# Chunked softmax (max, exp, mask per 512 columns), layer norm folded into the Relu activation, and a reordered prologue and hand-over between layers in a two-layer GAT kernel

A Trainium2 kernel in raw Bass, reviewed for correctness before it was run.

## The reference

~~~python
import numpy as np
import jax
import jax.numpy as jnp
def _softmax(x, axis=-1):
    return jax.nn.softmax(x, axis=axis)
def _gelu(x):
    return jax.nn.gelu(x, approximate=True)
def _silu(x):
    return jax.nn.silu(x)
def _sigmoid(x):
    return jax.nn.sigmoid(x)
def _layernorm(x, axis=-1, eps=1e-05):
    m = jnp.mean(x, axis=axis, keepdims=True)
    v = jnp.var(x, axis=axis, keepdims=True)
    return (x - m) / jnp.sqrt(v + eps)
def _scatter_add(tgt, idx, src, axis=0):
    return tgt.at[idx].add(src)
def _segment_sum(src, seg, n):
    return jax.ops.segment_sum(src, seg, n)
kernel_name = 'mk_adj_preln_d1_adj_r2_e1ec0a'
def setup_inputs(seed: int=0):
    np.random.seed(seed)
    _w = jnp.asarray
    def _rec_inputs():
        import jax
        import jax.numpy as jnp
        _gk = jax.random.key(seed)
        x = -0.0002928 + 1 * jax.random.normal(jax.random.fold_in(_gk, 1), (2048, 256), jnp.float32)
        _a = jax.random.bernoulli(jax.random.fold_in(_gk, 2), 0.00390625, (2048, 2048))
        _a = jnp.logical_or(_a, jnp.swapaxes(_a, -1, -2))
        _a = jnp.logical_or(_a, jnp.eye(2048, dtype=bool))
        _af = _a.astype(jnp.float32)
        adj = _af
        return (x, adj)
    x, adj = _rec_inputs()
    def _L0_gnn_setup():
        import jax, jax.numpy as jnp
        import numpy as np
        N = 4096
        D = 256
        L = 2
        NEG_SLOPE = 0.01
        def _gat_layer(x, W, adj):
            proj = x @ W
            Wh, Ws = jnp.split(proj, 2, axis=-1)
            scores = Wh @ Ws.T
            a = jax.nn.softmax(scores, axis=-1) * adj
            out = a @ Wh
            out = out + x
            return jax.nn.leaky_relu(out, NEG_SLOPE)
        key = jax.random.key(seed)
        k1, k2, k3 = jax.random.split(key, 3)
        inputs = jax.random.normal(k1, (N, D), dtype=jnp.float32)
        adj = jax.random.randint(k2, (N, N), 0, 2).astype(jnp.float32)
        W_stack = jax.random.normal(k3, (L, D, 2 * D), dtype=jnp.float32) * (1.0 / np.sqrt(D))
        return {'inputs': inputs, 'adj': adj, 'W_stack': W_stack}
    _L0_gnn_all = _L0_gnn_setup()
    _L0_gnn_in = {k: v for k, v in _L0_gnn_all.items() if k in ('W_stack',)}
    del _L0_gnn_all
    return {'x': x, 'adj': adj, 'L0_gnn_W_stack': _L0_gnn_in['W_stack']}
def reference(x, adj, L0_gnn_W_stack):
    import jax
    import jax.numpy as jnp
    def _L0_gnn_ref(inputs, adj, W_stack):
        import jax, jax.numpy as jnp
        import numpy as np
        N = 4096
        D = 256
        L = 2
        NEG_SLOPE = 0.01
        def _gat_layer(x, W, adj):
            proj = x @ W
            Wh, Ws = jnp.split(proj, 2, axis=-1)
            scores = Wh @ Ws.T
            a = jax.nn.softmax(scores, axis=-1) * adj
            out = a @ Wh
            out = out + x
            return jax.nn.leaky_relu(out, NEG_SLOPE)
        x = inputs
        for l in range(W_stack.shape[0]):
            x = _gat_layer(x, W_stack[l], adj)
        return x
    h = jnp.maximum(_layernorm(x, axis=-1), 0.0)
    x = x + _L0_gnn_ref(h, adj, L0_gnn_W_stack)
    return x
_drawn_inputs = setup_inputs
def setup_inputs(seed=0):
    import zlib
    import numpy as np
    out = dict(_drawn_inputs(seed))
    spreads = {}
    factors = {}
    for name, (base, spread) in spreads.items():
        noise = np.random.default_rng([zlib.crc32(name.encode()), seed]).standard_normal(out[name].shape)
        drawn = base * np.exp(spread * noise) if base else spread * noise
        out[name] = jnp.asarray(drawn.astype(out[name].dtype))
    for name, factor in factors.items():
        out[name] = (out[name] * factor).astype(out[name].dtype)
    return out
~~~

## The kernel before

This version passed the check below.

~~~python
import concourse.bass as bass
from concourse import mybir
from contextlib import ExitStack
P = 128
N, D, LAYERS = 2048, 256, 2
TILES = N // P
KD = D // P
BANK = 512
CHUNKS = N // BANK
TPC = BANK // P
HI, LO = 0, 1
PASSES = ((HI, HI), (HI, LO), (LO, HI))
EPS = 1e-05
SLOPE = 0.01
F32 = mybir.dt.float32
F32R = mybir.dt.float32r
ALU = mybir.AluOpType
ACT = mybir.ActivationFunctionType
AX = mybir.AxisListType
def gat_kernel(nc, x, adj, weights, out):
    ctx = ExitStack()
    with ctx:
        def sb(name, shape, dt=F32):
            return ctx.enter_context(nc.sbuf_tensor(name, shape, dt))
        def sem(name):
            return ctx.enter_context(nc.semaphore(name))
        hT = sb("hT", [P, 2, KD, N], F32R)
        wsT = sb("wsT", [P, 2, KD, N], F32R)
        wh_nat = sb("wh_nat", [P, TILES, 2, D], F32R)
        h_nat = sb("h_nat", [P, TILES, D])
        adj_sb = sb("adj_sb", [P, 2, N])
        probs = sb("probs", [P, 2, N])
        pT = sb("pT", [P, 2, TILES, P], F32R)
        wh_tile = sb("wh_tile", [P, 2, 2, KD, P], F32R)
        w_raw = sb("w_raw", [P, KD, 2 * D])
        w_hl = sb("w_hl", [P, 2, KD, 2 * D], F32R)
        h_new = sb("h_new", [P, 2, D])
        z = sb("z", [P, D])
        x_tile = sb("x_tile", [P, 2, D])
        ident = sb("ident", [P, P])
        ident_r = sb("ident_r", [P, P], F32R)
        negmax = sb("negmax", [P, 1])
        rowsum = sb("rowsum", [P, 2, 1])
        rinv = sb("rinv", [P, 1])
        stats = sb("stats", [P, CHUNKS, TPC, 6])
        meanvar = sb("meanvar", [P, CHUNKS, TPC, 2])
        var_eps = sb("var_eps", [P, CHUNKS, TPC])
        std0 = sb("std0", [P, CHUNKS, TPC])
        std_inv0 = sb("std_inv0", [P, CHUNKS, TPC])
        quot = sb("quot", [P, CHUNKS, TPC])
        std = sb("std", [P, CHUNKS, TPC])
        rstd = sb("rstd", [P, CHUNKS, TPC])
        ps = ctx.enter_context(nc.psum_tensor("ps", [P, 8, BANK], F32))
        scores = ps[:, 0:CHUNKS, :].rearrange("p c n -> p (c n)")
        def tbank(q):
            return ps[:, CHUNKS + q % 2, :]
        def prod(par):
            return ps[:, CHUNKS + 2 + par, 0:D]
        def hTbank(par):
            return ps[:, CHUNKS + 2 + par, D:2 * D]
        def pair_bank(u):
            return ps[:, CHUNKS + 2 + u % 2, :].rearrange("p (k n) -> p k n", k=KD)
        def bits(ap):
            return ap.bitcast(F32)
        x_in = [sem(f"x_in{c}") for c in range(CHUNKS)]
        w_in = [sem(f"w_in{n}") for n in range(LAYERS)]
        adj_in = [sem(f"adj_in{b}") for b in range(2)]
        xt_in = [sem(f"xt_in{b}") for b in range(2)]
        stored = [sem(f"stored{b}") for b in range(2)]
        ident_done = sem("ident_done")
        identr_done = sem("identr_done")
        stats_done = sem("stats_done")
        aggr_done = sem("aggr_done")
        vareps_done = sem("vareps_done")
        sqrt_done = sem("sqrt_done")
        newton_done = sem("newton_done")
        centred_done = sem("centred_done")
        ln_ready = sem("ln_ready")
        pair_done = sem("pair_done")
        pair_hi = sem("pair_hi")
        pair_lo = sem("pair_lo")
        w_hi = sem("w_hi")
        w_lo = sem("w_lo")
        hT_done = sem("hT_done")
        hT_hi = sem("hT_hi")
        hT_lo = sem("hT_lo")
        saved = sem("saved")
        proj_done = sem("proj_done")
        proj_hi = sem("proj_hi")
        proj_lo = sem("proj_lo")
        nat_done = sem("nat_done")
        nat_out = sem("nat_out")
        tile_ready = sem("tile_ready")
        scores_done = sem("scores_done")
        max_done = sem("max_done")
        exp_done = sem("exp_done")
        mask_done = sem("mask_done")
        tr_done = sem("tr_done")
        pT_hi = sem("pT_hi")
        pT_lo = sem("pT_lo")
        prod_done = sem("prod_done")
        rinv_done = sem("rinv_done")
        z_done = sem("z_done")
        leaky_done = sem("leaky_done")
        h_ready = sem("h_ready")
        block = ctx.enter_context(nc.Block())
        def two(eng, first, last, step):
            with eng.Fori(first, last, 2) as i:
                step(i, 0)
                step(i + 1, 1)
        @block.sync
        def _(sp):
            for c in range(CHUNKS):
                sp.dma_start(h_nat[:, TPC * c:TPC * (c + 1), :],
                             x[BANK * c:BANK * (c + 1), :].rearrange("(t p) d -> p t d", p=P)).then_inc(x_in[c], 16)
            sp.dma_start(w_raw[:, :, :], weights[0].rearrange("(k p) n -> p k n", p=P)).then_inc(w_in[0], 16)
            def load_adj(i, par):
                sp.dma_start(adj_sb[:, par, :], adj[bass.ds(i * P, P), :]).then_inc(adj_in[par], 16)
            load_adj(0, 0)
            load_adj(1, 1)
            sp.wait_ge(w_lo, 1)
            sp.dma_start(w_raw[:, :, :], weights[1].rearrange("(k p) n -> p k n", p=P)).then_inc(w_in[1], 16)
            def next_adj(layer, i, par):
                sp.wait_ge(mask_done, layer * TILES + i - 1)
                load_adj(i, par)
            two(sp, 2, TILES - 1, lambda i, par: next_adj(0, i, par))
            def load_x(i, par):
                sp.dma_start(x_tile[:, par, :], x[bass.ds(i * P, P), :]).then_inc(xt_in[par], 16)
            def store(i, par):
                sp.wait_ge(h_ready, TILES + i + 1)
                sp.dma_start(out[bass.ds(i * P, P), :], h_new[:, par, :]).then_inc(stored[par], 16)
            load_x(0, 0)
            load_x(1, 1)
            next_adj(1, 0, 0)
            next_adj(1, 1, 1)
            next_adj(1, 2, 0)
            next_adj(1, 3, 1)
            store(0, 0)
            load_x(2, 0)
            def step(i, par):
                next_adj(1, i, par)
                store(i - 3, 1 - par)
                load_x(i - 1, 1 - par)
            two(sp, 4, TILES - 1, step)
            store(TILES - 3, 1)
            load_x(TILES - 1, 1)
            store(TILES - 2, 0)
            store(TILES - 1, 1)
            for b in range(2):
                sp.wait_ge(stored[b], 16 * (TILES // 2))
        @block.gpsimd
        def _(pool):
            nc.gpsimd.memset(ident[:, :], 0.0).then_inc(ident_done, 1)
            pool.wait_ge(ident_done, 1)
            nc.gpsimd.affine_select(out=ident[:, :], in_=ident[:, :], compare_op=ALU.not_equal, fill=1.0,
                                    base=0, pattern=[[-1, P]], channel_multiplier=1).then_inc(ident_done, 1)
            def save_h(i, par):
                pool.wait_ge(h_ready, i + 1)
                nc.gpsimd.tensor_copy(h_nat[:, bass.ds(i, 1), :].rearrange("p a d -> p (a d)"),
                                      h_new[:, par, :]).then_inc(saved, 1)
            def take_tile(layer, i, par):
                if not (layer == 0 and isinstance(i, int) and i < 2):
                    pool.wait_ge(scores_done, layer * TILES + i - 1)
                nc.gpsimd.tensor_copy(
                    wh_tile[:, par, :, :, :].rearrange("p h k n -> p (h k) n"),
                    hT[:, :, :, bass.ds(i * P, P)].rearrange("p h k n -> p (h k) n")).then_inc(tile_ready, 1)
            for layer in range(LAYERS):
                pool.wait_ge(proj_lo, 4 * CHUNKS * (layer + 1))
                take_tile(layer, 0, 0)
                take_tile(layer, 1, 1)
                if layer == 0:
                    def step(i, par):
                        take_tile(0, i, par)
                        save_h(i - 2, par)
                    two(pool, 2, TILES - 1, step)
                    save_h(TILES - 2, 0)
                    save_h(TILES - 1, 1)
                else:
                    two(pool, 2, TILES - 1, lambda i, par: take_tile(1, i, par))
        @block.tensor
        def _(pe):
            def transpose_pair(u):
                pe.wait_ge(ln_ready, 2 * u + 2)
                if u >= 2:
                    pe.wait_ge(pair_lo, u - 1)
                for t in range(2):
                    for k in range(KD):
                        last = nc.tensor.transpose(pair_bank(u)[:, k, t * P:(t + 1) * P],
                                                   h_nat[:, 2 * u + t, k * P:(k + 1) * P], ident[:, :])
                last.then_inc(pair_done, 1)
            def transpose_h(i, par):
                pe.wait_ge(h_ready, i + 1)
                for k in range(KD):
                    last = nc.tensor.transpose(hTbank(par)[:, k * P:(k + 1) * P],
                                               h_new[:, par, k * P:(k + 1) * P], ident[:, :])
                last.then_inc(hT_done, 1)
            def proj_bank(layer, c, b):
                if b == 0:
                    if layer:
                        pe.wait_ge(hT_lo, TPC * (c + 1))
                    else:
                        pe.wait_ge(pair_lo, TPC // 2 * (c + 1))
                    if c == 0:
                        pe.wait_ge(w_lo, layer + 1)
                        if layer:
                            pe.wait_ge(exp_done, TILES * layer)
                if c > 0:
                    pe.wait_ge(proj_lo, 4 * (CHUNKS * layer + c - 1) + b + 1)
                m = (b + KD) % (2 * KD)
                n = 0
                for k in range(KD):
                    for wh, mh in PASSES:
                        last = nc.tensor.matmul(ps[:, b, :], w_hl[:, wh, k, m * P:(m + 1) * P],
                                                hT[:, mh, k, c * BANK:(c + 1) * BANK],
                                                start=(n == 0), stop=(n == KD * len(PASSES) - 1))
                        n += 1
                last.then_inc(proj_done, 1)
            def nat(layer, i):
                pe.wait_ge(proj_lo, 4 * (CHUNKS * layer + i // TPC + 1))
                if i >= 2:
                    pe.wait_ge(nat_out, TILES * layer + i - 1)
                elif layer:
                    pe.wait_ge(pT_lo, 4 * TILES * layer)
                dst = tbank(i).bitcast(F32R)
                for n, (half, k) in enumerate(((HI, 0), (HI, 1), (LO, 0), (LO, 1))):
                    last = nc.tensor.transpose(dst[:, n * P:(n + 1) * P], hT[:, half, k, i * P:(i + 1) * P],
                                               ident_r[:, :])
                last.then_inc(nat_done, 1)
            def project(layer, c, between=lambda b: None):
                for b in range(4):
                    proj_bank(layer, c, b)
                    if c and b:
                        nat(layer, TPC * (c - 1) + b - 1)
                    between(b)
                if c:
                    nat(layer, TPC * c - 1)
            def score_chunk(layer, i, par, q):
                if q == 0:
                    pe.wait_ge(tile_ready, TILES * layer + i + 1)
                    if not (isinstance(i, int) and i == 0):
                        pe.wait_ge(exp_done, TILES * layer + i)
                if isinstance(i, int) and i == 0:
                    pe.wait_ge(proj_lo, 4 * (CHUNKS * (layer + 1) - 1) + max(q + 1, 2 if q == CHUNKS - 1 else 0))
                n = 0
                for k in range(KD):
                    for sh, mh in PASSES:
                        last = nc.tensor.matmul(ps[:, q, :], wh_tile[:, par, sh, k, :],
                                                wsT[:, mh, k, q * BANK:(q + 1) * BANK],
                                                start=(n == 0), stop=(n == KD * len(PASSES) - 1))
                        n += 1
                if q == CHUNKS - 1:
                    last.then_inc(scores_done, 1)
            def transpose_group(layer, i, par, q):
                g = TILES * layer + i
                if q == 0:
                    pe.wait_ge(mask_done, g + 1)
                if isinstance(i, int) and i == 0 and q < 2:
                    pe.wait_ge(nat_out, (layer + 1) * TILES)
                else:
                    pe.wait_ge(pT_lo, 4 * g + q - 1)
                for t in range(TPC):
                    j = q * TPC + t
                    last = nc.tensor.transpose(tbank(q)[:, t * P:(t + 1) * P],
                                               probs[:, par, j * P:(j + 1) * P], ident[:, :])
                last.then_inc(tr_done, 1)
            def product_quarter(layer, i, par, q):
                g = TILES * layer + i
                pe.wait_ge(pT_lo, 4 * g + q + 1)
                if q == 0:
                    if not (isinstance(i, int) and i < 2):
                        pe.wait_ge(h_ready, g - 1)
                        if layer == 0:
                            pe.wait_ge(hT_lo, i - 1)
                    elif layer:
                        pe.wait_ge(hT_lo, TILES)
                for t in range(TPC):
                    j = q * TPC + t
                    for n, (sh, mh) in enumerate(PASSES):
                        last = nc.tensor.matmul(prod(par), pT[:, sh, j, :], wh_nat[:, j, mh, :],
                                                start=(j == 0 and n == 0),
                                                stop=(j == TILES - 1 and n == len(PASSES) - 1))
                if q == CHUNKS - 1:
                    last.then_inc(prod_done, 1)
            def cycle(layer, i, par, head, with_hT=True):
                head(0)
                head(1)
                transpose_group(layer, i - 1, 1 - par, 0)
                head(2)
                if with_hT:
                    transpose_h(i - 2, par)
                transpose_group(layer, i - 1, 1 - par, 1)
                head(3)
                transpose_group(layer, i - 1, 1 - par, 2)
                product_quarter(layer, i - 1, 1 - par, 0)
                transpose_group(layer, i - 1, 1 - par, 3)
                for q in range(1, CHUNKS):
                    product_quarter(layer, i - 1, 1 - par, q)
            pe.wait_ge(ident_done, 2)
            pe.wait_ge(identr_done, 1)
            transpose_pair(0)
            transpose_pair(1)
            for c in range(CHUNKS):
                def next_pairs(b):
                    if c + 1 < CHUNKS and b in (1, 2):
                        transpose_pair(2 * (c + 1) + b - 1)
                project(0, c, next_pairs)
            for layer in range(LAYERS):
                score_chunk(layer, 0, 0, 0)
                score_chunk(layer, 0, 0, 1)
                nat(layer, TILES - 4)
                nat(layer, TILES - 3)
                score_chunk(layer, 0, 0, 2)
                nat(layer, TILES - 2)
                score_chunk(layer, 0, 0, 3)
                nat(layer, TILES - 1)
                cycle(layer, 1, 1, lambda q: score_chunk(layer, 1, 1, q), with_hT=False)
                two(pe, 2, TILES - 1,
                    lambda i, par: cycle(layer, i, par, lambda q: score_chunk(layer, i, par, q), with_hT=layer == 0))
                if layer + 1 < LAYERS:
                    cycle(layer, TILES, 0, lambda q: proj_bank(layer + 1, 0, q))
                    project(layer + 1, 1, lambda b: transpose_h(TILES - 1, 1) if b == 1 else None)
                    for c in range(2, CHUNKS):
                        project(layer + 1, c)
                else:
                    cycle(layer, TILES, 0, lambda q: None, with_hT=False)
        @block.scalar
        def _(act):
            def copy(dst, src):
                return nc.scalar.activation(dst, src, ACT.Copy)
            def split_w(layer):
                act.wait_ge(w_in[layer], 16)
                if layer:
                    act.wait_ge(proj_done, 4 * CHUNKS)
                copy(w_hl[:, HI, :, :], w_raw[:, :, :]).then_inc(w_hi, 1)
            def hi_pair(u):
                act.wait_ge(pair_done, u + 1)
                copy(hT[:, HI, :, 2 * u * P:2 * (u + 1) * P], pair_bank(u)).then_inc(pair_hi, 1)
            def hi_hT(i, par):
                act.wait_ge(hT_done, i + 1)
                copy(hT[:, HI, :, bass.ds(i * P, P)],
                     hTbank(par).rearrange("p (k n) -> p k n", k=KD)).then_inc(hT_hi, 1)
            def hi_proj(layer, c, b):
                act.wait_ge(proj_done, 4 * (CHUNKS * layer + c) + (b + 1 if b < 2 else 4))
                dst = wsT if b < KD else hT
                copy(dst[:, HI, b % KD, c * BANK:(c + 1) * BANK], ps[:, b, :]).then_inc(proj_hi, 1)
            def nat(layer, i):
                act.wait_ge(nat_done, TILES * layer + i + 1)
                copy(wh_nat[:, i, :, :].rearrange("p h d -> p (h d)"), tbank(i)).then_inc(nat_out, 1)
            def project(layer, c, between=lambda b: None):
                for b in range(4):
                    if b < KD:
                        hi_proj(layer, c, b)
                    if c and b:
                        nat(layer, TPC * (c - 1) + b - 1)
                    between(b)
                hi_proj(layer, c, 2)
                hi_proj(layer, c, 3)
                if c:
                    nat(layer, TPC * c - 1)
            def exps(layer, i, par):
                act.wait_ge(max_done, TILES * layer + i + 1)
                nc.scalar.activation(probs[:, par, :], scores, ACT.Exp, bias=negmax[:, :],
                                     accum_out=rowsum[:, par, :]).then_inc(exp_done, 1)
            def hi_pT(layer, i, q):
                g = TILES * layer + i
                act.wait_ge(tr_done, 4 * g + q + 1)
                if q == 0 and not (layer == 0 and isinstance(i, int) and i == 0):
                    act.wait_ge(prod_done, g)
                copy(pT[:, HI, q * TPC:(q + 1) * TPC, :].rearrange("p j n -> p (j n)"), tbank(q)).then_inc(pT_hi, 1)
            def cycle(layer, i, par, with_hT=True, with_scores=True):
                hi_pT(layer, i - 1, 0)
                if with_hT:
                    hi_hT(i - 2, par)
                hi_pT(layer, i - 1, 1)
                hi_pT(layer, i - 1, 2)
                hi_pT(layer, i - 1, 3)
                if with_scores:
                    exps(layer, i, par)
            def norm(c):
                act.wait_ge(vareps_done, c + 1)
                nc.scalar.activation(std0[:, c, :], var_eps[:, c, :], ACT.Sqrt).then_inc(sqrt_done, 1)
            def relu(c):
                for i in range(TPC * c, TPC * (c + 1)):
                    act.wait_ge(centred_done, i + 1)
                    nc.scalar.activation(h_nat[:, i, :], h_nat[:, i, :], ACT.Relu, scale=2.0).then_inc(ln_ready, 1)
            norm(0)
            split_w(0)
            relu(0)
            norm(1)
            hi_pair(0)
            hi_pair(1)
            relu(1)
            for c in range(CHUNKS):
                def next_pairs(b):
                    if c + 2 < CHUNKS and b == 0:
                        norm(c + 2)
                    if c + 1 < CHUNKS and b in (1, 2):
                        hi_pair(2 * (c + 1) + b - 1)
                    if c + 2 < CHUNKS and b == 3:
                        relu(c + 2)
                project(0, c, next_pairs)
            for layer in range(LAYERS):
                for i in range(TILES - 4, TILES):
                    nat(layer, i)
                exps(layer, 0, 0)
                cycle(layer, 1, 1, with_hT=False)
                two(act, 2, TILES - 1, lambda i, par: cycle(layer, i, par, with_hT=layer == 0))
                if layer + 1 < LAYERS:
                    split_w(layer + 1)
                    hi_proj(layer + 1, 0, 0)
                    hi_proj(layer + 1, 0, 1)
                    hi_pT(layer, TILES - 1, 0)
                    hi_hT(TILES - 2, 0)
                    hi_pT(layer, TILES - 1, 1)
                    hi_proj(layer + 1, 0, 2)
                    hi_proj(layer + 1, 0, 3)
                    hi_pT(layer, TILES - 1, 2)
                    hi_pT(layer, TILES - 1, 3)
                    project(layer + 1, 1, lambda b: hi_hT(TILES - 1, 1) if b == 1 else None)
                    for c in range(2, CHUNKS):
                        project(layer + 1, c)
                else:
                    cycle(layer, TILES, 0, with_hT=False, with_scores=False)
        @block.vector
        def _(dve):
            def rest(dst, src, hi):
                return nc.vector.tensor_tensor(dst, src, bits(hi), ALU.subtract)
            def split_w(layer):
                dve.wait_ge(w_hi, layer + 1)
                rest(w_hl[:, LO, :, :].rearrange("p k n -> p (k n)"), w_raw[:, :, :].rearrange("p k n -> p (k n)"),
                     w_hl[:, HI, :, :].rearrange("p k n -> p (k n)")).then_inc(w_lo, 1)
            def lo_pair(u):
                dve.wait_ge(pair_hi, u + 1)
                cols = slice(2 * u * P, 2 * (u + 1) * P)
                rest(hT[:, LO, :, cols], pair_bank(u), hT[:, HI, :, cols]).then_inc(pair_lo, 1)
            def lo_hT(i, par):
                dve.wait_ge(hT_hi, i + 1)
                rest(hT[:, LO, :, bass.ds(i * P, P)], hTbank(par).rearrange("p (k n) -> p k n", k=KD),
                     hT[:, HI, :, bass.ds(i * P, P)]).then_inc(hT_lo, 1)
            def lo_proj(layer, c, b):
                dve.wait_ge(proj_hi, 4 * (CHUNKS * layer + c) + b + 1)
                dst = wsT if b < KD else hT
                cols = slice(c * BANK, (c + 1) * BANK)
                rest(dst[:, LO, b % KD, cols], ps[:, b, :], dst[:, HI, b % KD, cols]).then_inc(proj_lo, 1)
            def project(layer, c, between=lambda b: None):
                for b in range(4):
                    if b < KD:
                        lo_proj(layer, c, b)
                    between(b)
                lo_proj(layer, c, 2)
                lo_proj(layer, c, 3)
            def maxima(layer, i):
                dve.wait_ge(scores_done, TILES * layer + i + 1)
                nc.vector.tensor_reduce(negmax[:, :], scores, AX.X, ALU.max, negate=True).then_inc(max_done, 1)
            def mask(layer, i, par):
                g = TILES * layer + i
                dve.wait_ge(exp_done, g + 1)
                dve.wait_ge(adj_in[par], 8 * (g - par) + 16)
                nc.vector.tensor_tensor(probs[:, par, :], probs[:, par, :], adj_sb[:, par, :],
                                        ALU.mult).then_inc(mask_done, 1)
            def lo_pT(layer, i, q):
                dve.wait_ge(pT_hi, 4 * (TILES * layer + i) + q + 1)
                js = slice(q * TPC, (q + 1) * TPC)
                rest(pT[:, LO, js, :].rearrange("p j n -> p (j n)"), tbank(q),
                     pT[:, HI, js, :].rearrange("p j n -> p (j n)")).then_inc(pT_lo, 1)
            def tail(layer, i, par):
                g = TILES * layer + i
                nc.vector.reciprocal(rinv[:, :], rowsum[:, par, :]).then_inc(rinv_done, 1)
                dve.wait_ge(rinv_done, g + 1)
                dve.wait_ge(prod_done, g + 1)
                nc.vector.scalar_tensor_tensor(
                    out=z[:, :], in0=prod(par), scalar=rinv[:, :],
                    in1=h_nat[:, bass.ds(i, 1), :].rearrange("p a d -> p (a d)"),
                    op0=ALU.mult, op1=ALU.add).then_inc(z_done, 1)
                dve.wait_ge(z_done, g + 1)
                early = isinstance(i, int) and i < 2
                if layer == 0:
                    if not early:
                        dve.wait_ge(hT_done, i - 1)
                        dve.wait_ge(saved, i - 1)
                elif early:
                    dve.wait_ge(hT_done, TILES)
                    dve.wait_ge(saved, TILES)
                else:
                    dve.wait_ge(stored[par], 8 * (i - par))
                ins = nc.vector.scalar_tensor_tensor(out=h_new[:, par, :], in0=z[:, :], scalar=SLOPE, in1=z[:, :],
                                                     op0=ALU.mult, op1=ALU.max)
                if layer + 1 < LAYERS:
                    ins.then_inc(h_ready, 1)
                else:
                    ins.then_inc(leaky_done, 1)
                    dve.wait_ge(leaky_done, i + 1)
                    dve.wait_ge(xt_in[par], 8 * (i - par) + 16)
                    nc.vector.tensor_tensor(h_new[:, par, :], h_new[:, par, :], x_tile[:, par, :],
                                            ALU.add).then_inc(h_ready, 1)
            def cycle(layer, i, par, with_tail=True, with_scores=True):
                if with_tail:
                    tail(layer, i - 2, par)
                lo_pT(layer, i - 1, 0)
                if with_tail and layer == 0:
                    lo_hT(i - 2, par)
                lo_pT(layer, i - 1, 1)
                if with_scores:
                    maxima(layer, i)
                lo_pT(layer, i - 1, 2)
                lo_pT(layer, i - 1, 3)
                if with_scores:
                    mask(layer, i, par)
            dve.wait_ge(ident_done, 2)
            nc.vector.tensor_copy(ident_r[:, :], ident[:, :]).then_inc(identr_done, 1)
            def norm(c):
                dve.wait_ge(x_in[c], 16)
                for t in range(TPC):
                    nc.vector.bn_stats(stats[:, c, t, :], h_nat[:, TPC * c + t, :]).then_inc(stats_done, 1)
                for t in range(TPC):
                    dve.wait_ge(stats_done, TPC * c + t + 1)
                    nc.vector.bn_aggr(meanvar[:, c, t, :], stats[:, c, t, :]).then_inc(aggr_done, 1)
                dve.wait_ge(aggr_done, TPC * (c + 1))
                nc.vector.tensor_scalar_add(var_eps[:, c, :], meanvar[:, c, :, 1], EPS).then_inc(vareps_done, 1)
            def centre(c):
                dve.wait_ge(sqrt_done, c + 1)
                nc.vector.reciprocal(std_inv0[:, c, :], std0[:, c, :]).then_inc(newton_done, 1)
                dve.wait_ge(newton_done, 4 * c + 1)
                nc.vector.tensor_tensor(quot[:, c, :], var_eps[:, c, :], std_inv0[:, c, :],
                                        ALU.mult).then_inc(newton_done, 1)
                dve.wait_ge(newton_done, 4 * c + 2)
                nc.vector.tensor_tensor(std[:, c, :], std0[:, c, :], quot[:, c, :], ALU.add).then_inc(newton_done, 1)
                dve.wait_ge(newton_done, 4 * c + 3)
                nc.vector.reciprocal(rstd[:, c, :], std[:, c, :]).then_inc(newton_done, 1)
                dve.wait_ge(newton_done, 4 * c + 4)
                for t in range(TPC):
                    i = TPC * c + t
                    nc.vector.tensor_scalar(h_nat[:, i, :], h_nat[:, i, :], meanvar[:, c, t, 0:1], rstd[:, c, t:t + 1],
                                            ALU.subtract, ALU.mult).then_inc(centred_done, 1)
            norm(0)
            norm(1)
            centre(0)
            split_w(0)
            centre(1)
            lo_pair(0)
            lo_pair(1)
            for c in range(CHUNKS):
                def next_pairs(b):
                    if c + 2 < CHUNKS and b == 0:
                        norm(c + 2)
                    if c + 1 < CHUNKS and b in (1, 2):
                        lo_pair(2 * (c + 1) + b - 1)
                    if c + 2 < CHUNKS and b == 2:
                        centre(c + 2)
                project(0, c, next_pairs)
            for layer in range(LAYERS):
                maxima(layer, 0)
                mask(layer, 0, 0)
                cycle(layer, 1, 1, with_tail=False)
                cycle(layer, 2, 0)
                cycle(layer, 3, 1)
                two(dve, 4, TILES - 1, lambda i, par: cycle(layer, i, par))
                if layer + 1 < LAYERS:
                    split_w(layer + 1)
                    tail(layer, TILES - 2, 0)
                    lo_proj(layer + 1, 0, 0)
                    lo_proj(layer + 1, 0, 1)
                    lo_pT(layer, TILES - 1, 0)
                    lo_hT(TILES - 2, 0)
                    lo_pT(layer, TILES - 1, 1)
                    lo_proj(layer + 1, 0, 2)
                    lo_proj(layer + 1, 0, 3)
                    lo_pT(layer, TILES - 1, 2)
                    lo_pT(layer, TILES - 1, 3)
                    tail(layer, TILES - 1, 1)
                    project(layer + 1, 1, lambda b: lo_hT(TILES - 1, 1) if b == 1 else None)
                    for c in range(2, CHUNKS):
                        project(layer + 1, c)
                else:
                    cycle(layer, TILES, 0, with_scores=False)
                    tail(layer, TILES - 1, 1)
def kernel(x, adj, L0_gnn_W_stack):
    import numpy as np
    import concourse.bacc as bacc
    from concourse.bass_utils import run_bass_kernel_spmd
    nc = bacc.Bacc("TRN2", target_bir_lowering=False, num_devices=1)
    arrays = {"x": np.ascontiguousarray(x), "adj": np.ascontiguousarray(adj),
              "weights": np.ascontiguousarray(L0_gnn_W_stack)}
    aps = [nc.dram_tensor(n, a.shape, mybir.dt.from_np(a.dtype), kind="ExternalInput").ap()
           for n, a in arrays.items()]
    out = nc.dram_tensor("out", (N, D), F32, kind="ExternalOutput").ap()
    gat_kernel(nc, *aps, out)
    result = run_bass_kernel_spmd(nc, [arrays], core_ids=[0])
    return result.results[0]["out"]
~~~

## The change

The change splits each row tile's softmax into four 512-column chunks, so that PE, ACT and DVE hand scores, exponentials and masked probabilities to each other bank by bank instead of a whole tile at a time. Chunk maxima and chunk sums go to `chunkmax` and `chunksum`, and `norms` combines the sums into a double-buffered `rinv`. Layer norm becomes one ACT Relu per tile with per-partition `scale=rstd` and `bias=shift`, which removes the DVE centring pass. The first weight load, `split_w(0)` and the norm/root/affine steps are moved so that the first projection starts sooner, and the first `take_tile` calls and `split_w(1)` are moved earlier as well.

~~~diff
--- before.py
+++ after.py
@@ -39,20 +39,22 @@
         x_tile = sb("x_tile", [P, 2, D])
         ident = sb("ident", [P, P])
         ident_r = sb("ident_r", [P, P], F32R)
         negmax = sb("negmax", [P, 1])
-        rowsum = sb("rowsum", [P, 2, 1])
-        rinv = sb("rinv", [P, 1])
+        chunkmax = sb("chunkmax", [P, CHUNKS])
+        chunksum = sb("chunksum", [P, 2, CHUNKS])
+        rowsum = sb("rowsum", [P, 1])
+        rinv = sb("rinv", [P, 2, 1])
         stats = sb("stats", [P, CHUNKS, TPC, 6])
         meanvar = sb("meanvar", [P, CHUNKS, TPC, 2])
         var_eps = sb("var_eps", [P, CHUNKS, TPC])
         std0 = sb("std0", [P, CHUNKS, TPC])
         std_inv0 = sb("std_inv0", [P, CHUNKS, TPC])
         quot = sb("quot", [P, CHUNKS, TPC])
         std = sb("std", [P, CHUNKS, TPC])
         rstd = sb("rstd", [P, CHUNKS, TPC])
+        shift = sb("shift", [P, CHUNKS, TPC])
         ps = ctx.enter_context(nc.psum_tensor("ps", [P, 8, BANK], F32))
-        scores = ps[:, 0:CHUNKS, :].rearrange("p c n -> p (c n)")
         def tbank(q):
             return ps[:, CHUNKS + q % 2, :]
         def prod(par):
             return ps[:, CHUNKS + 2 + par, 0:D]
@@ -73,9 +75,9 @@
         aggr_done = sem("aggr_done")
         vareps_done = sem("vareps_done")
         sqrt_done = sem("sqrt_done")
         newton_done = sem("newton_done")
-        centred_done = sem("centred_done")
+        shift_done = sem("shift_done")
         ln_ready = sem("ln_ready")
         pair_done = sem("pair_done")
         pair_hi = sem("pair_hi")
         pair_lo = sem("pair_lo")
@@ -91,15 +93,17 @@
         nat_done = sem("nat_done")
         nat_out = sem("nat_out")
         tile_ready = sem("tile_ready")
         scores_done = sem("scores_done")
+        chunkmax_done = sem("chunkmax_done")
         max_done = sem("max_done")
         exp_done = sem("exp_done")
         mask_done = sem("mask_done")
         tr_done = sem("tr_done")
         pT_hi = sem("pT_hi")
         pT_lo = sem("pT_lo")
         prod_done = sem("prod_done")
+        rowsum_done = sem("rowsum_done")
         rinv_done = sem("rinv_done")
         z_done = sem("z_done")
         leaky_done = sem("leaky_done")
         h_ready = sem("h_ready")
@@ -110,19 +114,20 @@
                 step(i + 1, 1)
         @block.sync
         def _(sp):
             for c in range(CHUNKS):
+                if c == 1:
+                    sp.dma_start(w_raw[:, :, :], weights[0].rearrange("(k p) n -> p k n", p=P)).then_inc(w_in[0], 16)
                 sp.dma_start(h_nat[:, TPC * c:TPC * (c + 1), :],
                              x[BANK * c:BANK * (c + 1), :].rearrange("(t p) d -> p t d", p=P)).then_inc(x_in[c], 16)
-            sp.dma_start(w_raw[:, :, :], weights[0].rearrange("(k p) n -> p k n", p=P)).then_inc(w_in[0], 16)
             def load_adj(i, par):
                 sp.dma_start(adj_sb[:, par, :], adj[bass.ds(i * P, P), :]).then_inc(adj_in[par], 16)
             load_adj(0, 0)
             load_adj(1, 1)
             sp.wait_ge(w_lo, 1)
             sp.dma_start(w_raw[:, :, :], weights[1].rearrange("(k p) n -> p k n", p=P)).then_inc(w_in[1], 16)
             def next_adj(layer, i, par):
-                sp.wait_ge(mask_done, layer * TILES + i - 1)
+                sp.wait_ge(mask_done, CHUNKS * (layer * TILES + i - 1))
                 load_adj(i, par)
             two(sp, 2, TILES - 1, lambda i, par: next_adj(0, i, par))
             def load_x(i, par):
                 sp.dma_start(x_tile[:, par, :], x[bass.ds(i * P, P), :]).then_inc(xt_in[par], 16)
@@ -159,16 +164,17 @@
                 nc.gpsimd.tensor_copy(h_nat[:, bass.ds(i, 1), :].rearrange("p a d -> p (a d)"),
                                       h_new[:, par, :]).then_inc(saved, 1)
             def take_tile(layer, i, par):
                 if not (layer == 0 and isinstance(i, int) and i < 2):
-                    pool.wait_ge(scores_done, layer * TILES + i - 1)
+                    pool.wait_ge(scores_done, CHUNKS * (layer * TILES + i - 1))
                 nc.gpsimd.tensor_copy(
                     wh_tile[:, par, :, :, :].rearrange("p h k n -> p (h k) n"),
                     hT[:, :, :, bass.ds(i * P, P)].rearrange("p h k n -> p (h k) n")).then_inc(tile_ready, 1)
             for layer in range(LAYERS):
-                pool.wait_ge(proj_lo, 4 * CHUNKS * (layer + 1))
+                pool.wait_ge(proj_lo, 4 * CHUNKS * layer + 4)
                 take_tile(layer, 0, 0)
                 take_tile(layer, 1, 1)
+                pool.wait_ge(proj_lo, 4 * CHUNKS * (layer + 1))
                 if layer == 0:
                     def step(i, par):
                         take_tile(0, i, par)
                         save_h(i - 2, par)
@@ -201,10 +207,10 @@
                     else:
                         pe.wait_ge(pair_lo, TPC // 2 * (c + 1))
                     if c == 0:
                         pe.wait_ge(w_lo, layer + 1)
-                        if layer:
-                            pe.wait_ge(exp_done, TILES * layer)
+                if c == 0 and layer:
+                    pe.wait_ge(exp_done, CHUNKS * (TILES * layer - 1) + b + 1)
                 if c > 0:
                     pe.wait_ge(proj_lo, 4 * (CHUNKS * layer + c - 1) + b + 1)
                 m = (b + KD) % (2 * KD)
                 n = 0
@@ -236,25 +242,23 @@
                     nat(layer, TPC * c - 1)
             def score_chunk(layer, i, par, q):
                 if q == 0:
                     pe.wait_ge(tile_ready, TILES * layer + i + 1)
-                    if not (isinstance(i, int) and i == 0):
-                        pe.wait_ge(exp_done, TILES * layer + i)
-                if isinstance(i, int) and i == 0:
+                if not (isinstance(i, int) and i == 0):
+                    pe.wait_ge(exp_done, CHUNKS * (TILES * layer + i - 1) + q + 1)
+                else:
                     pe.wait_ge(proj_lo, 4 * (CHUNKS * (layer + 1) - 1) + max(q + 1, 2 if q == CHUNKS - 1 else 0))
                 n = 0
                 for k in range(KD):
                     for sh, mh in PASSES:
                         last = nc.tensor.matmul(ps[:, q, :], wh_tile[:, par, sh, k, :],
                                                 wsT[:, mh, k, q * BANK:(q + 1) * BANK],
                                                 start=(n == 0), stop=(n == KD * len(PASSES) - 1))
                         n += 1
-                if q == CHUNKS - 1:
-                    last.then_inc(scores_done, 1)
+                last.then_inc(scores_done, 1)
             def transpose_group(layer, i, par, q):
                 g = TILES * layer + i
-                if q == 0:
-                    pe.wait_ge(mask_done, g + 1)
+                pe.wait_ge(mask_done, CHUNKS * g + q + 1)
                 if isinstance(i, int) and i == 0 and q < 2:
                     pe.wait_ge(nat_out, (layer + 1) * TILES)
                 else:
                     pe.wait_ge(pT_lo, 4 * g + q - 1)
@@ -307,12 +311,12 @@
             for layer in range(LAYERS):
                 score_chunk(layer, 0, 0, 0)
                 score_chunk(layer, 0, 0, 1)
                 nat(layer, TILES - 4)
+                score_chunk(layer, 0, 0, 2)
                 nat(layer, TILES - 3)
-                score_chunk(layer, 0, 0, 2)
+                score_chunk(layer, 0, 0, 3)
                 nat(layer, TILES - 2)
-                score_chunk(layer, 0, 0, 3)
                 nat(layer, TILES - 1)
                 cycle(layer, 1, 1, lambda q: score_chunk(layer, 1, 1, q), with_hT=False)
                 two(pe, 2, TILES - 1,
                     lambda i, par: cycle(layer, i, par, lambda q: score_chunk(layer, i, par, q), with_hT=layer == 0))
@@ -356,12 +360,13 @@
                 hi_proj(layer, c, 2)
                 hi_proj(layer, c, 3)
                 if c:
                     nat(layer, TPC * c - 1)
-            def exps(layer, i, par):
-                act.wait_ge(max_done, TILES * layer + i + 1)
-                nc.scalar.activation(probs[:, par, :], scores, ACT.Exp, bias=negmax[:, :],
-                                     accum_out=rowsum[:, par, :]).then_inc(exp_done, 1)
+            def exps(layer, i, par, q):
+                if q == 0:
+                    act.wait_ge(max_done, TILES * layer + i + 1)
+                nc.scalar.activation(probs[:, par, q * BANK:(q + 1) * BANK], ps[:, q, :], ACT.Exp, bias=negmax[:, :],
+                                     accum_out=chunksum[:, par, q:q + 1]).then_inc(exp_done, 1)
             def hi_pT(layer, i, q):
                 g = TILES * layer + i
                 act.wait_ge(tr_done, 4 * g + q + 1)
                 if q == 0 and not (layer == 0 and isinstance(i, int) and i == 0):
@@ -372,42 +377,53 @@
                 if with_hT:
                     hi_hT(i - 2, par)
                 hi_pT(layer, i - 1, 1)
                 hi_pT(layer, i - 1, 2)
+                if with_scores:
+                    exps(layer, i, par, 0)
+                    exps(layer, i, par, 1)
                 hi_pT(layer, i - 1, 3)
                 if with_scores:
-                    exps(layer, i, par)
-            def norm(c):
+                    exps(layer, i, par, 2)
+                    exps(layer, i, par, 3)
+            def root(c):
                 act.wait_ge(vareps_done, c + 1)
                 nc.scalar.activation(std0[:, c, :], var_eps[:, c, :], ACT.Sqrt).then_inc(sqrt_done, 1)
             def relu(c):
-                for i in range(TPC * c, TPC * (c + 1)):
-                    act.wait_ge(centred_done, i + 1)
-                    nc.scalar.activation(h_nat[:, i, :], h_nat[:, i, :], ACT.Relu, scale=2.0).then_inc(ln_ready, 1)
-            norm(0)
+                act.wait_ge(shift_done, c + 1)
+                for t in range(TPC):
+                    i = TPC * c + t
+                    nc.scalar.activation(h_nat[:, i, :], h_nat[:, i, :], ACT.Relu, bias=shift[:, c, t:t + 1],
+                                         scale=rstd[:, c, t:t + 1]).then_inc(ln_ready, 1)
+            root(0)
             split_w(0)
             relu(0)
-            norm(1)
             hi_pair(0)
             hi_pair(1)
+            root(1)
             relu(1)
             for c in range(CHUNKS):
                 def next_pairs(b):
-                    if c + 2 < CHUNKS and b == 0:
-                        norm(c + 2)
+                    if c + 2 < CHUNKS and b == 2:
+                        root(c + 2)
                     if c + 1 < CHUNKS and b in (1, 2):
                         hi_pair(2 * (c + 1) + b - 1)
                     if c + 2 < CHUNKS and b == 3:
                         relu(c + 2)
                 project(0, c, next_pairs)
             for layer in range(LAYERS):
-                for i in range(TILES - 4, TILES):
-                    nat(layer, i)
-                exps(layer, 0, 0)
+                nat(layer, TILES - 4)
+                nat(layer, TILES - 3)
+                nat(layer, TILES - 2)
+                exps(layer, 0, 0, 0)
+                nat(layer, TILES - 1)
+                for q in range(1, CHUNKS):
+                    exps(layer, 0, 0, q)
                 cycle(layer, 1, 1, with_hT=False)
+                if layer + 1 < LAYERS:
+                    split_w(layer + 1)
                 two(act, 2, TILES - 1, lambda i, par: cycle(layer, i, par, with_hT=layer == 0))
                 if layer + 1 < LAYERS:
-                    split_w(layer + 1)
                     hi_proj(layer + 1, 0, 0)
                     hi_proj(layer + 1, 0, 1)
                     hi_pT(layer, TILES - 1, 0)
                     hi_hT(TILES - 2, 0)
@@ -448,29 +464,40 @@
                         lo_proj(layer, c, b)
                     between(b)
                 lo_proj(layer, c, 2)
                 lo_proj(layer, c, 3)
-            def maxima(layer, i):
-                dve.wait_ge(scores_done, TILES * layer + i + 1)
-                nc.vector.tensor_reduce(negmax[:, :], scores, AX.X, ALU.max, negate=True).then_inc(max_done, 1)
-            def mask(layer, i, par):
+            def maxima(layer, i, q):
+                n = CHUNKS * (TILES * layer + i) + q + 1
+                dve.wait_ge(scores_done, n)
+                nc.vector.tensor_reduce(chunkmax[:, q:q + 1], ps[:, q, :], AX.X, ALU.max).then_inc(chunkmax_done, 1)
+                if q == CHUNKS - 1:
+                    dve.wait_ge(chunkmax_done, n)
+                    nc.vector.tensor_reduce(negmax[:, :], chunkmax[:, :], AX.X, ALU.max,
+                                            negate=True).then_inc(max_done, 1)
+            def mask(layer, i, par, q):
                 g = TILES * layer + i
-                dve.wait_ge(exp_done, g + 1)
-                dve.wait_ge(adj_in[par], 8 * (g - par) + 16)
-                nc.vector.tensor_tensor(probs[:, par, :], probs[:, par, :], adj_sb[:, par, :],
+                dve.wait_ge(exp_done, CHUNKS * g + q + 1)
+                if q == 0:
+                    dve.wait_ge(adj_in[par], 8 * (g - par) + 16)
+                cols = slice(q * BANK, (q + 1) * BANK)
+                nc.vector.tensor_tensor(probs[:, par, cols], probs[:, par, cols], adj_sb[:, par, cols],
                                         ALU.mult).then_inc(mask_done, 1)
+            def norms(layer, i, par):
+                g = TILES * layer + i
+                nc.vector.tensor_reduce(rowsum[:, :], chunksum[:, par, :], AX.X, ALU.add).then_inc(rowsum_done, 1)
+                dve.wait_ge(rowsum_done, g + 1)
+                nc.vector.reciprocal(rinv[:, par, :], rowsum[:, :]).then_inc(rinv_done, 1)
             def lo_pT(layer, i, q):
                 dve.wait_ge(pT_hi, 4 * (TILES * layer + i) + q + 1)
                 js = slice(q * TPC, (q + 1) * TPC)
                 rest(pT[:, LO, js, :].rearrange("p j n -> p (j n)"), tbank(q),
                      pT[:, HI, js, :].rearrange("p j n -> p (j n)")).then_inc(pT_lo, 1)
             def tail(layer, i, par):
                 g = TILES * layer + i
-                nc.vector.reciprocal(rinv[:, :], rowsum[:, par, :]).then_inc(rinv_done, 1)
                 dve.wait_ge(rinv_done, g + 1)
                 dve.wait_ge(prod_done, g + 1)
                 nc.vector.scalar_tensor_tensor(
-                    out=z[:, :], in0=prod(par), scalar=rinv[:, :],
+                    out=z[:, :], in0=prod(par), scalar=rinv[:, par, :],
                     in1=h_nat[:, bass.ds(i, 1), :].rearrange("p a d -> p (a d)"),
                     op0=ALU.mult, op1=ALU.add).then_inc(z_done, 1)
                 dve.wait_ge(z_done, g + 1)
                 early = isinstance(i, int) and i < 2
@@ -495,18 +522,28 @@
                                             ALU.add).then_inc(h_ready, 1)
             def cycle(layer, i, par, with_tail=True, with_scores=True):
                 if with_tail:
                     tail(layer, i - 2, par)
+                if with_scores:
+                    maxima(layer, i, 0)
+                    maxima(layer, i, 1)
                 lo_pT(layer, i - 1, 0)
+                if with_scores:
+                    maxima(layer, i, 2)
                 if with_tail and layer == 0:
                     lo_hT(i - 2, par)
                 lo_pT(layer, i - 1, 1)
                 if with_scores:
-                    maxima(layer, i)
+                    maxima(layer, i, 3)
                 lo_pT(layer, i - 1, 2)
+                if with_scores:
+                    mask(layer, i, par, 0)
+                    mask(layer, i, par, 1)
                 lo_pT(layer, i - 1, 3)
                 if with_scores:
-                    mask(layer, i, par)
+                    mask(layer, i, par, 2)
+                    mask(layer, i, par, 3)
+                    norms(layer, i, par)
             dve.wait_ge(ident_done, 2)
             nc.vector.tensor_copy(ident_r[:, :], ident[:, :]).then_inc(identr_done, 1)
             def norm(c):
                 dve.wait_ge(x_in[c], 16)
@@ -516,48 +553,51 @@
                     dve.wait_ge(stats_done, TPC * c + t + 1)
                     nc.vector.bn_aggr(meanvar[:, c, t, :], stats[:, c, t, :]).then_inc(aggr_done, 1)
                 dve.wait_ge(aggr_done, TPC * (c + 1))
                 nc.vector.tensor_scalar_add(var_eps[:, c, :], meanvar[:, c, :, 1], EPS).then_inc(vareps_done, 1)
-            def centre(c):
+            def affine(c):
                 dve.wait_ge(sqrt_done, c + 1)
                 nc.vector.reciprocal(std_inv0[:, c, :], std0[:, c, :]).then_inc(newton_done, 1)
                 dve.wait_ge(newton_done, 4 * c + 1)
-                nc.vector.tensor_tensor(quot[:, c, :], var_eps[:, c, :], std_inv0[:, c, :],
-                                        ALU.mult).then_inc(newton_done, 1)
+                nc.vector.scalar_tensor_tensor(out=quot[:, c, :], in0=var_eps[:, c, :], scalar=0.5,
+                                               in1=std_inv0[:, c, :], op0=ALU.mult, op1=ALU.mult).then_inc(newton_done, 1)
                 dve.wait_ge(newton_done, 4 * c + 2)
-                nc.vector.tensor_tensor(std[:, c, :], std0[:, c, :], quot[:, c, :], ALU.add).then_inc(newton_done, 1)
+                nc.vector.scalar_tensor_tensor(out=std[:, c, :], in0=std0[:, c, :], scalar=0.5,
+                                               in1=quot[:, c, :], op0=ALU.mult, op1=ALU.add).then_inc(newton_done, 1)
                 dve.wait_ge(newton_done, 4 * c + 3)
                 nc.vector.reciprocal(rstd[:, c, :], std[:, c, :]).then_inc(newton_done, 1)
                 dve.wait_ge(newton_done, 4 * c + 4)
-                for t in range(TPC):
-                    i = TPC * c + t
-                    nc.vector.tensor_scalar(h_nat[:, i, :], h_nat[:, i, :], meanvar[:, c, t, 0:1], rstd[:, c, t:t + 1],
-                                            ALU.subtract, ALU.mult).then_inc(centred_done, 1)
+                nc.vector.scalar_tensor_tensor(out=shift[:, c, :], in0=meanvar[:, c, :, 0], scalar=-1.0,
+                                               in1=rstd[:, c, :], op0=ALU.mult, op1=ALU.mult).then_inc(shift_done, 1)
             norm(0)
-            norm(1)
-            centre(0)
+            affine(0)
             split_w(0)
-            centre(1)
             lo_pair(0)
             lo_pair(1)
+            norm(1)
+            affine(1)
             for c in range(CHUNKS):
                 def next_pairs(b):
-                    if c + 2 < CHUNKS and b == 0:
-                        norm(c + 2)
                     if c + 1 < CHUNKS and b in (1, 2):
                         lo_pair(2 * (c + 1) + b - 1)
                     if c + 2 < CHUNKS and b == 2:
-                        centre(c + 2)
+                        norm(c + 2)
+                    if c + 2 < CHUNKS and b == 3:
+                        affine(c + 2)
                 project(0, c, next_pairs)
             for layer in range(LAYERS):
-                maxima(layer, 0)
-                mask(layer, 0, 0)
+                for q in range(CHUNKS):
+                    maxima(layer, 0, q)
+                for q in range(CHUNKS):
+                    mask(layer, 0, 0, q)
+                norms(layer, 0, 0)
                 cycle(layer, 1, 1, with_tail=False)
+                if layer + 1 < LAYERS:
+                    split_w(layer + 1)
                 cycle(layer, 2, 0)
                 cycle(layer, 3, 1)
                 two(dve, 4, TILES - 1, lambda i, par: cycle(layer, i, par))
                 if layer + 1 < LAYERS:
-                    split_w(layer + 1)
                     tail(layer, TILES - 2, 0)
                     lo_proj(layer + 1, 0, 0)
                     lo_proj(layer + 1, 0, 1)
                     lo_pT(layer, TILES - 1, 0)
~~~

## The check

The check is the build for the chip, then a run in the instruction-level simulator with its race detector on. The run must end, and the outputs must be finite and agree with the reference within bounds. The ways it can end:

A. it passes
B. a data race: two accesses to the same memory (SBUF, PSUM or DRAM) that nothing orders, a PSUM bank conflict among them
C. a semaphore race: a wait that different increments can meet, or an increment or clear that is not ordered with a wait and can change what the wait sees
D. deadlock or hang: instructions wait on each other for ever, whether the build finds the cycle, the simulator stops, or the run times out
E. NaN or inf turns up in an output or on the way
F. wrong values: finite, but they differ from the reference by more than the check allows
G. a read of memory that was never written or still holds another tile's data, or an access out of bounds
H. the build refuses the kernel: no space, an operand or instruction that the hardware rules do not allow, or a check of the builder such as low-precision accumulation
I. the chip stops the program with an error

## The review, before the run

**Prologue order between ACT and DVE (least trusted).** The norm, root and affine steps moved to different places in the two `next_pairs` helpers, so the two streams must be merged by count.

Before the projection loop:
- DVE runs `norm(0)`, `affine(0)`, `split_w(0)`, `lo_pair(0)`, `lo_pair(1)`, `norm(1)`, `affine(1)`. `vareps_done` reaches 2.
- ACT runs `root(0)`, `split_w(0)`, `relu(0)`, `hi_pair(0)`, `hi_pair(1)`, `root(1)`, `relu(1)`. `pair_hi` reaches 2 and `ln_ready` reaches 8.
- This part merges without a cycle.

At c=0, b=0 and b=1, ACT does `hi_proj` 0 and 1 and then `hi_pair(2)`, so `pair_hi` is 3. DVE follows with `lo_proj` 0 and 1 and `lo_pair(2)`.

At c=0, b=2:
- ACT first runs `root(c + 2)`, which is `act.wait_ge(vareps_done, 3)`. Only afterwards does it run `hi_pair(3)`, the increment that takes `pair_hi` to 4.
- DVE first runs `lo_pair(3)`, which is `dve.wait_ge(pair_hi, u + 1)` with u=3, so it needs 4. Only afterwards does it run `norm(c + 2)`, the increment that takes `vareps_done` to 3.

Each engine waits for an increment that stands behind the other engine's wait. Both streams run in order, and no other instruction increments either semaphore. The old code had `norm(c + 2)` on both engines at b == 0, ahead of the pairs, so it had no crossing.

The rest then stops:
- PE can issue `transpose_pair(3)` and bank 3, then sticks in `proj_bank(0, 1, 0)` on `pair_lo` 4, with the count at 3.
- Pool waits for `proj_lo` 4, with the count at 2.
- SP passes `w_lo` and waits for `mask_done` 4.

**Earlier failures looked for.** None found.
- `h_nat`: the in-place Relu follows `shift_done`, which follows the DVE's `x_in` and `stats_done` waits.
- `rstd` and `shift`: `newton_done` 4c+4 is waited before `shift` is formed. ACT reads both after `shift_done`.
- `w_raw`: its reload waits for `w_lo`, which follows both readers.
- Pair banks: reuse waits for `pair_lo`, u-1.
- SBUF: about 182 KiB per partition plus small tiles, which fits. A `[P,1]` scale and bias are legal activation operands.

**Steady state, had it been reached.**
- Scores banks: PE waits for `exp_done` at `CHUNKS * (TILES * layer + i - 1) + q + 1`. The exp of a chunk follows `max_done`, so the DVE's read is covered too.
- `negmax` and `chunkmax`: the next tile's chunk scores wait for the previous tile's exps, so reuse is ordered.
- `chunksum`: `norms` runs after mask 3 has waited for all four exps. Reuse two tiles later is ordered through `max_done`.
- `rinv[par]`: `tail(i-2)` reads it and waits for `z_done` before `norms(i)` rewrites it.
- `mask_done`: scaled by CHUNKS in `next_adj` and in `transpose_group`. `scores_done` is scaled in `take_tile`.
- Cycle order: ACT's exps 0 and 1 precede `hi_pT(…, 3)`. DVE's masks 0 and 1 precede `lo_pT(…, 3)`, so these agree.
- `split_w(1)`: both engines place it after cycle 1, and it waits for `proj_done` 16.
- Early `take_tile`: `proj_lo` 16·layer+4 covers chunk 0 of `hT`, which holds tiles 0 and 1.

**Numerics.** `std = 0.5*std0 + 0.5*var/std0` is the Newton step. Relu of `rstd*x - mean*rstd` equals the old form with its factor of 2. Summing four chunk sums is sound.

The place that deserves the least trust is the order of `root` against `hi_pair` on ACT, set against `lo_pair` and `norm` on DVE, at b == 2.

A 2%, B 1%, C 0.5%, D 94%, E 0.5%, F 0.5%, G 0.5%, H 0.5%, I 0.5%

Forecast: D.

## The result

The version deadlocked.

~~~text
DeadlockException: Deadlock detected!
simulate(): machine quiescent with 31 timeline(s) still parked — deadlock:
  core 0 I-1727: parked on SemWait { wait: SyncWait { sync_type: semaphore, id: 116, ant_name: Some("vareps_done"), wait_mode: sem_ge_imm, wait_value: Some(3), wait_reg: None }, receive_overhead_ns: 8 }
  core 0 I-1729: parked on DeviceAcquire { device: Engine { engine: Activation, component: WAIT_STAGE }, role: OTHER, parts: DeviceParts { mask: 65535, mode: 0 } }
  core 0 I-1731: parked on DeviceAcquire { device: Engine { engine: Activation, component: WAIT_STAGE }, role: OTHER, parts: DeviceParts { mask: 65535, mode: 0 } }
  core 0 I-1732: parked on DeviceAcquire { device: Engine { engine: Activation, component: WAIT_STAGE }, role: OTHER, parts: DeviceParts { mask: 65535, mode: 0 } }
  core 0 I-1733: parked on DeviceAcquire { device: Engine { engine: Activation, component: WAIT_STAGE }, role: OTHER, parts: DeviceParts { mask: 65535, mode: 0 } }
  core 0 I-1734: parked on DeviceAcquire { device: Engine { engine: Activation, component: WAIT_STAGE }, role: OTHER, parts: DeviceParts { mask: 65535, mode: 0 } }
  core 0 I-1736: parked on DeviceAcquire { device: Engine { engine: Activation, component: WAIT_STAGE }, role: OTHER, parts: DeviceParts { mask: 65535, mode: 0 } }
  core 0 I-1738: parked on DeviceAcquire { device: Engine { engine: Activation, component: WAIT_STAGE }, role: OTHER, parts: DeviceParts { mask: 65535, mode: 0 } }
  core 0 I-1740: parked on DeviceAcquire { device: Engine { engine: Activation, component: WAIT_STAGE }, role: OTHER, parts: DeviceParts { mask: 65535, mode: 0 } }
  core 0 I-1748: parked on DeviceAcquire { device: Engine { engine: Activation, component: ISSUE_QUEUE }, role: OTHER, parts: DeviceParts { mask: 65535, mode: 0 } }
  core 0 I-191: parked on SemWait { wait: SyncWait { sync_type: semaphore, id: 132, ant_name: Some("proj_lo"), wait_mode: sem_ge_imm, wait_value: Some(4), wait_reg: None }, receive_overhead_ns: 35 }
  core 0 I-192: parked on DeviceAcquire { device: Engine { engine: Pool, component: WAIT_STAGE }, role: OTHER, parts: DeviceParts { mask: 65535, mode: 0 } }
  core 0 I-195: parked on DeviceAcquire { device: Engine { engine: Pool, component: WAIT_STAGE }, role: OTHER, parts: DeviceParts { mask: 65535, mode: 0 } }
  core 0 I-2145: parked on SemWait { wait: SyncWait { sync_type: semaphore, id: 122, ant_name: Some("pair_hi"), wait_mode: sem_ge_imm, wait_value: Some(4), wait_reg: None }, receive_overhead_ns: 7 }
  c
~~~

## The repair

A later version passed the same check. Against the failing version:

~~~diff
--- before.py
+++ after.py
@@ -403,11 +403,10 @@
             relu(1)
             for c in range(CHUNKS):
                 def next_pairs(b):
-                    if c + 2 < CHUNKS and b == 2:
-                        root(c + 2)
                     if c + 1 < CHUNKS and b in (1, 2):
                         hi_pair(2 * (c + 1) + b - 1)
                     if c + 2 < CHUNKS and b == 3:
+                        root(c + 2)
                         relu(c + 2)
                 project(0, c, next_pairs)
             for layer in range(LAYERS):
~~~

## Which parts matter

Each of these was run through the same check:

- only the part of the repair at lines 406 to 407 (from `if c + 2 < CHUNKS and b == 2:`) of the failing version: deadlocked, as before
- only the part of the repair at lines 411 to 411 (from `relu(c + 2)`) of the failing version: deadlocked, as before

## Why

The fault is an ordering cycle between the ACT and DVE streams in the prologue, inside the two `next_pairs` helpers at chunk c=0, b == 2.

**Counts before that point.**
- On ACT, `hi_pair(0)` and `hi_pair(1)` run before the loop, and `hi_pair(2)` runs at c=0, b=1. `pair_hi` is then 3.
- On DVE, `norm(0)` and `norm(1)` run before the loop. `vareps_done` is then 2.

**The code order at c=0, b == 2.**
- ACT comes first to `root(c + 2)`, which begins with `act.wait_ge(vareps_done, c + 1)`. With argument 2 it needs 3. Behind it stands `hi_pair(3)`, the increment that takes `pair_hi` to 4.
- DVE comes first to `lo_pair(3)`, which begins with `dve.wait_ge(pair_hi, u + 1)`. It needs 4. Behind it stands `norm(2)`, the increment that takes `vareps_done` to 3.

ACT therefore waits for DVE's `norm(2)`, which is behind a DVE wait. That wait is for ACT's `hi_pair(3)`, which is behind the ACT wait. Each engine executes in order, and no other code increments these semaphores, so neither wait can end.

The message matches. One timeline is parked on `vareps_done` with value 3 and one on `pair_hi` with value 4. The Activation instructions parked on its wait stage and issue queue fit a stream that has stopped at its head.

The Pool wait on `proj_lo` 4 is a consequence. DVE has done `lo_proj` 0 and 1 of chunk 0 and does 2 and 3 only after the blocked call, so the count is 2. The printout is cut off before the remaining timelines.

The earlier version called `norm(c + 2)` at b == 0 on both engines, ahead of the pair calls, so its order did not cross. At c=1 the new order would have crossed again, `root(3)` against `hi_pair(5)`.

**The repair.** It deletes the `root` call at b == 2 on ACT and puts `root(c + 2)` at b == 3, just before `relu(c + 2)`. ACT now does `hi_pair(3)` before waiting for `vareps_done` 3. DVE's `lo_pair(3)` is released, it runs `norm(2)`, and `root(2)` is then released. DVE's `affine(2)`, at b == 3, waits for `sqrt_done` 3 from that root. ACT's `relu(2)` waits for `shift_done` 3 from that affine. The order has no crossing, and the same holds for c=1. This cures the cycle.

**The runs of parts.** Both halves are needed.
- Insertion alone leaves the first `root` at b == 2, so the original cycle stands. It deadlocked.
- Deletion alone removes every `root` for chunks 2 and 3. By the code, `affine(2)` then waits for `sqrt_done` 3, which nobody produces, and `relu(2)` waits behind it. It deadlocked too. The parked waits of that run are not printed, so this second mechanism is read from the code.

Nothing else changed in the repair. The chunked softmax, the folded layer norm, the weight-load order and the earlier `split_w` stand unaltered in the version that passed.

## On a chip

It would hang a chip as well, since the two waits depend only on semaphore counts and on each engine's own program order; this was not run on hardware. The Trainium skill's "Debugging Trainium Hangs" lists an unsatisfiable set of semaphore waits as a cause of a kernel hang, and its "PSUM — Partial Sum Buffer" page says the ScalarE and VectorE queues are strict FIFO.

## The review in hindsight

The forecast was right in letter and in cause. The deciding step was to merge the two `next_pairs` helpers by count at c=0, b=2. ACT has `root(c + 2)` in front of `hi_pair(3)`, DVE has `lo_pair(3)` in front of `norm(c + 2)`, and each wait value (3 and 4) was set against the last increment that comes before it.

The tool printed exactly those two semaphores and values, and the Pool wait on `proj_lo` 4 that the review had also predicted. Comparing with the old placement at b == 0 on both engines showed why the earlier version was free of the cycle. The passing repair also supports the review's finding that the softmax, `norms` and moved `split_w` code contain no fault that this check reports.

## What to carry to other kernels

When calls are moved within one in-order engine stream, write the streams of the engines that exchange semaphores side by side for that step. For each wait, check that the producing increment does not stand behind a wait on something the first engine issues later. Check the order of several calls under one shared condition such as `b == 2`, because a moved call can cross a neighbour even when every count is right. When moving a call to mend a cycle, both the removal and the new place are needed: here each half alone still deadlocked.
